# A change to a kernel

A Trainium2 kernel in Tile for eight cores. Each change is traced through the code before it is run; then its result is given, and at the end why.

## The inputs

From the reference program:

~~~python
kernel_name = 'mk_decoder_preln_d1_seqx_r4_251c52'
~~~

The reference program's inputs, by name, type and shape, before any split over the cores:

~~~text
x: bfloat16 [4, 1024, 256]
ctx_1024: bfloat16 [4, 77, 256]
L0_attn_qkv_w: bfloat16 [768, 256]
L0_attn_qkv_b: bfloat16 [768]
L0_attn_proj_w: bfloat16 [256, 256]
L0_attn_proj_b: bfloat16 [256]
L0_xattn_Wk: bfloat16 [256, 256]
L0_xattn_Wv: bfloat16 [256, 256]
L0_xattn_bv: bfloat16 [256]
L0_xattn_Wq: bfloat16 [256, 256]
L0_xattn_bq: bfloat16 [256]
L0_xattn_Wo: bfloat16 [256, 256]
L0_xattn_bo: bfloat16 [256]
L0_ffn_norm_weight: bfloat16 [256]
L0_ffn_router_w: bfloat16 [8, 256]
L0_ffn_router_b: bfloat16 [8]
L0_ffn_fc1_w: bfloat16 [8, 1024, 256]
L0_ffn_fc1_b: bfloat16 [8, 1024]
L0_ffn_fc2_w: bfloat16 [8, 256, 1024]
L0_ffn_fc2_b: bfloat16 [8, 256]
~~~

## The kernel

This version passes the check below. Parts that the changes do not touch are left out, as marked.

~~~python
import numpy as np
import ml_dtypes
import concourse.bass as bass
import concourse.tile as tile
from contextlib import ExitStack
from concourse import mybir
F32 = mybir.dt.float32
BF = mybir.dt.bfloat16
FH = mybir.dt.float16
AF = mybir.ActivationFunctionType
OP = mybir.AluOpType
AX = mybir.AxisListType
# ... lines 13 to 20 stand in the diff
    return {
        "x": (b, None, None),
        "ctx_1024": (b, None, None),
# ... lines 24 to 26 left out
def _tables():
    inv = (1.0 / np.float32(10000.0) ** (np.arange(0, 16, 2, dtype=np.float32) / np.float32(16))).astype(np.float32)
    fr = np.arange(1024).astype(np.float32)[:, None] * inv[None, :]
    emb = np.concatenate([fr, fr], -1)
    sgn = np.where(np.arange(16) % 2 == 0, -1.0, 1.0).astype(np.float32)
    cos = np.cos(emb)
# ... lines 33 to 37 left out
    for half in range(2):
        a, b = half * 512 + own, (1 - half) * 512 + oth
        res.append(np.concatenate([np.tile(m[i].T, (8, 1)) for i in (a, b) for m in (cos, sin)], 1))
    return np.ascontiguousarray(np.stack(res).astype(np.float16))
def _u16(a, dt):
    return np.ascontiguousarray(np.asarray(a).astype(dt)).view(np.uint16)
def kernel(tc: tile.TileContext, ins: dict, outs: list) -> None:
# ... lines 45 to 48 left out
    with ExitStack() as es:
        cpool = es.enter_context(tc.sbuf_pool(name="consts", bufs=1))
        wpool = es.enter_context(tc.sbuf_pool(name="work", bufs=2))
        epool = es.enter_context(tc.sbuf_pool(name="exps", bufs=3))
        ps1 = es.enter_context(ExitStack())
        pp = ps1.enter_context(tc.psum_pool(name="ps", bufs=2))
        pq = ps1.enter_context(tc.psum_pool(name="pq", bufs=1))
        nc.scalar.preload_act_table_set("natural_log_exp_and_others")
        def bank3(name, shape, dt):
            return pp.tile(shape, dt, name=name, tag="S")
        def bank1(name, shape, dt, tag):
            return pq.tile(shape, dt, name=name, tag=tag)
        idx = np.arange(128)
        perm = np.zeros((128, 128))
        perm[idx ^ 1, idx] = 1.0
        me = ((idx // 16) % 2 == 0).astype(np.float32)[:, None]
        ce = np.concatenate([_u16(np.eye(128), bf), _u16(perm, bf), _u16(np.eye(128), np.float16),
# ... lines 66 to 83 stand in the diff
        pid = nc.sync.partition_id()
        half = pid % 2
# ... lines 86 to 88 left out
        xo = x_d[0, bass.ds(half * 512, 512), :].rearrange("(a S t) d -> S a (t d)", a=16, S=8)
        nc.sync.dma_start(out=x_sb[:, 0:4, :].rearrange("p t d -> p (t d)"), in_=xo)
        wq_sb = cpool.tile([128, 6, 256], BF, name="wq_sb", tag="tH")
        nc.sync.dma_start(out=wq_sb[:], in_=ins["L0_attn_qkv_w"][:, :].rearrange("(i p) d -> p i d", p=128))
        tab = cpool.tile([128, 4, 512], FH, name="tab")
# ... lines 94 to 100 left out
        I_bf, P_bf, I_h = cet[:, 0:128], cet[:, 128:256], cet[:, 256:384].bitcast(FH)
# ... lines 102 to 105 left out
        for hh in range(2):
            nc.sync.dma_start(out=vrow[2 * hh:2 * hh + 2, :, 0:16],
                              in_=qb[512 + 128 * hh:640 + 128 * hh].rearrange("(j q d) -> q j d", j=4, q=2))
        wp_sb = cpool.tile([128, 2, 256], BF, name="wp_sb")
        nc.sync.dma_start(out=wp_sb[:], in_=ins["L0_attn_proj_w"][:, :].rearrange("(i p) d -> p i d", p=128))
        pb_b = cpool.tile([128, 256], BF, name="pb_b")
        nc.sync.dma_start(out=pb_b[:], in_=ins["L0_attn_proj_b"][:].unsqueeze(0).to_broadcast([128, 256]))
        w1_sb = cpool.tile([128, 8, 256], BF, name="w1_sb", tag="tC")
        nc.sync.dma_start(out=w1_sb[:], in_=ins["L0_ffn_fc1_w"][0, :, :].rearrange("(i p) d -> p i d", p=128))
        w2_sb = cpool.tile([128, 2, 1024], BF, name="w2_sb", tag="tD")
        nc.sync.dma_start(out=w2_sb[:], in_=ins["L0_ffn_fc2_w"][0, :, :].rearrange("(i p) d -> p i d", p=128))
        clt = cpool.tile([128, NCL], BF, name="clt")
        nc.sync.dma_start(out=clt[:], in_=cl_d[:, :])
        o = 0
# ... lines 120 to 130 stand in the diff
        for n in ("Wk", "Wv", "Wq", "Wo"):
            xw[n] = cpool.tile([128, 2, 257], BF, name="x" + n)
            nc.sync.dma_start(out=xw[n][:, :, 0:256], in_=ins["L0_xattn_" + n][:, :].rearrange("(i p) d -> p i d", p=128))
        xrow = cpool.tile([2, 2, 128], BF, name="xrow")
        nc.sync.dma_start(out=xrow[0:1], in_=ins["L0_xattn_bq"][:].unsqueeze(0).rearrange("a (i p) -> a i p", p=128))
        nc.sync.dma_start(out=xrow[1:2], in_=ins["L0_xattn_bv"][:].unsqueeze(0).rearrange("a (i p) -> a i p", p=128))
        bo_row = cpool.tile([1, 256], BF, name="bo_row")
        nc.sync.dma_start(out=bo_row[:], in_=ins["L0_xattn_bo"][:].unsqueeze(0))
        nw_row = cpool.tile([2, 128], BF, name="nw_row")
# ... lines 140 to 145 stand in the diff
        nc.sync.dma_start(out=b1_sb[:], in_=ins["L0_ffn_fc1_b"][:, :].rearrange("e (f p) -> (e f) p", p=128))
        b2_sb = cpool.tile([8, 256], BF, name="b2_sb")
        nc.sync.dma_start(out=b2_sb[:], in_=ins["L0_ffn_fc2_b"][:, :])
# ... lines 149 to 165 left out
        order.enter_context(tc.manual_schedule(engines={mybir.EngineType.PE}))
# ... lines 167 to 182 left out
        for dh in range(2):
# ... lines 184 to 205 left out
        def ln_stats(src, dst):
            st = wpool.tile([128, 6], F32, name="bnst")
            nc.vector.bn_stats(out=st[:], in_=src)
            nc.vector.bn_aggr(out=dst, in_=st[:])
# ... lines 210 to 219 left out
        def ln1_t(hb):
            if hb == 0:
                pt = bank3("pxt", [128, 2, 512], FH)
            else:
                pt = bank1("pxt1", [128, 2, 512], FH, "O")
# ... lines 225 to 232 left out
        def rope_a(which, hh, ti, tag="M"):
# ... lines 234 to 238 left out
            t1 = wpool.tile([128, 512], FH, name="t1")
            nc.vector.scalar_tensor_tensor(out=t1[:], in0=a[:], scalar=bcol[:, bi:bi + 1], in1=tab[:, 2 * ti, :], op0=OP.add, op1=OP.mult)
            rst[which, hh, ti] = t1
        def rope_b(which, hh, ti, early=False, tag="M"):
            col, bi = (0, hh) if which == "q" else (256, 2 + hh)
            c0 = col + 128 * hh
            t1 = rst[which, hh, ti]
            r = bank1("pr2", [128, 512], F32, tag)
            for dh in range(2):
                nc.tensor.matmul(r[:], lhsT=WR[:, dh, c0:c0 + 128], rhs=xT[ti][:, dh, :], start=(dh == 0), stop=(dh == 1))
            t2 = wpool.tile([128, 512], FH, name="t2")
            if early:
                rb = wpool.tile([128, 512], FH, name="rb")
                nc.scalar.activation(rb[:], r[:], AF.Identity, bias=bcol[:, 4 + bi:5 + bi])
                nc.vector.tensor_tensor(out=t2[:], in0=rb[:], in1=tab[:, 2 * ti + 1, :], op=OP.mult)
            else:
                nc.vector.scalar_tensor_tensor(out=t2[:], in0=r[:], scalar=bcol[:, 4 + bi:5 + bi], in1=tab[:, 2 * ti + 1, :], op0=OP.add, op1=OP.mult)
            if which == "q":
# ... lines 257 to 267 stand in the diff
            pv = bank1("pv", [128, 2, 256], F32, tag)
            for k in range(2):
                kt = kt2 * 2 + k
                for dh in range(2):
                    nc.tensor.matmul(pv[:, k, :], lhsT=xT[kt // 4][:, dh, (kt % 4) * 128:(kt % 4 + 1) * 128], rhs=WT[:, dh, 512:768],
                                     start=(dh == 0), stop=(dh == 1))
            dst, src = vaug[:, kt2 * 2:kt2 * 2 + 2, :, 0:16], pv[:].rearrange("p k (h d) -> p k h d", d=16)
            if eng is nc.scalar:
                nc.scalar.copy(dst, src)
            else:
                nc.vector.tensor_copy(dst, src)
# ... lines 279 to 285 left out
        AT = [[cpool.tile([128, 256], BF, name=f"AT{qc}{qd}") for qd in range(4)] for qc in range(2)]
# ... lines 287 to 299 left out
        def emit_pv(g, e):
            done = []
            for k in range(2):
                for u, (qc, hh, par, kp, j) in enumerate(groups[g]):
                    kt = 2 * kp + k
                    qd = 2 * hh + par
# ... lines 306 to 310 left out
                    if kt == 7 and j == 3:
                        done.append((qc, qd))
            for qc, qd in done:
                finish_quad(qc, qd)
        def finish_quad(qc, qd):
            ot = wpool.tile([128, 8, 32], F32, name="ot")
            nc.vector.transpose(ot[:].rearrange("p a b -> p (a b)"), ohalf[0][:, qd % 2, :])
            rr = rall[qc][:, qd, :]
            nc.vector.reciprocal(rr, ot[:, :, 16])
            an = anorm[qd % 2]
            nc.vector.tensor_tensor(out=an[:, :, 0:16], in0=ot[:, :, 0:16], in1=rr.unsqueeze(2).to_broadcast([128, 8, 16]), op=OP.mult)
# ... lines 322 to 328 stand in the diff
                for qd in range(4):
                    hh, par = qd // 2, qd % 2
                    src = wp_sb[:, f, 128 * hh:128 * hh + 128].rearrange("p (j q d) -> p j q d", q=2, d=16)[:, :, par, :]
                    nc.gpsimd.tensor_copy(wpad[:, f, qd, :, 0:16], src)
        def side_wp1(f):
            p = bank1("pwp", [128, 4, 128], BF, "M")
            for qd in range(4):
                nc.tensor.transpose(p[:, qd, :], wpad[:, f, qd, :, :].rearrange("p a b -> p (a b)"), I_bf)
            nc.vector.tensor_copy(WPT[:, :, f * 128:(f + 1) * 128], p[:])
        xst = {}
        def side_x012():
# ... lines 340 to 348 left out
            ctxT = cpool.tile([128, 2, 77], BF, name="ctxT")
            nc.vector.tensor_copy(ctxT[:], p[:, 8:164].rearrange("p (a b) -> p a b", a=2)[:, :, 0:77])
# ... lines 351 to 354 left out
            xst["cols"], xst["ctxT"], xst["woT"] = cols, ctxT, woT
            xst["B"] = cpool.tile([128, 2, 257], FH, name="Bm")
            xst["CT"] = cpool.tile([128, 2, 256], FH, name="CT")
        def side_x3(m):
# ... lines 359 to 365 stand in the diff
            for m in range(2):
# ... lines 367 to 378 stand in the diff
        def side_x5():
            p = bank1("px5", [128, 2, 256], F32, "M")
            for m in range(2):
                for e in range(2):
                    nc.tensor.matmul(p[:, m, :], lhsT=xw["Wv"][:, e, m * 128:(m + 1) * 128], rhs=xst["woT"][:, e, :], start=(e == 0), stop=(e == 1))
            nc.vector.tensor_copy(xst["CT"][:], p[:])
        def side_x7():
            p = bank1("px7", [77, 256], F32, "M")
            for k in range(2):
                nc.tensor.matmul(p[:], lhsT=xst["ctxT"][:, k, :], rhs=xst["CT"][:, k, :], start=(k == 0), stop=False)
            nc.tensor.matmul(p[:], lhsT=ONE_h[0:1, 0:77], rhs=xst["brow"][:], start=False, stop=True)
# ... lines 390 to 394 left out
        def side_w1(q4):
            p = bank1("pw1", [128, 4, 128], BF, "M")
            dh, fq = q4 // 2, q4 % 2
# ... lines 398 to 400 left out
        def side_w2(q4):
            p = bank1("pw2", [128, 2, 256], BF, "M")
            for k in range(2):
                f = q4 * 2 + k
                for h in range(2):
                    nc.tensor.transpose(p[:, k, h * 128:(h + 1) * 128], w2_sb[:, h, f * 128:(f + 1) * 128], I_bf)
            nc.vector.tensor_copy(mine2[:, q4 * 2:q4 * 2 + 2, :], p[:])
        def exchange(dst, src, **pat):
            with tc.collective(replica_groups=GROUPS, shared_outs=[dst], sems=1) as cc:
                (recv,) = cc.sems
                inc = cc.remote_dma_broadcast_einops(dst, src, remote_sem=recv, **pat)
                cc.wait_inc(recv, inc, acquire=[dst])
# ... lines 413 to 426 stand in the diff
            p = bank1("pvb", [128, 4], BF, "M")
            nc.tensor.transpose(p[:], vrow[:].rearrange("p a b -> p (a b)"), I_bf[0:4, 0:4])
            vcol = cpool.tile([128, 4], BF, name="vcol")
            nc.vector.tensor_copy(vcol[:], p[:])
            xst["vcol"] = vcol
        def side_vb1():
            p = bank1("pvb2", [128, 256], F32, "M")
            for qd in range(4):
                nc.tensor.matmul(p[:], lhsT=xst["vcol"][:, qd:qd + 1].to_broadcast([128, 128]), rhs=WPT[:, qd, :], start=(qd == 0), stop=(qd == 3))
            pbe = cpool.tile([128, 256], F32, name="pbe")
# ... lines 437 to 490 stand in the diff
        def t_et(qc):
            pe = bank1("pet", [77, 256], FH, "M")
            for k in range(2):
                nc.tensor.transpose(pe[:, k * 128:(k + 1) * 128], st["es", qc][:, k, :], I_h)
            esT = cpool.tile([77, 256], FH, name=f"esT{qc}")
# ... lines 496 to 537 stand in the diff
            ex = cpool.tile([128, 2, 8], F32, name=f"ex{qc}")
            nc.scalar.activation(ex[:], lg[:], AF.Exp)
# ... lines 540 to 555 stand in the diff
            0: [lambda: proj_v(2, nc.vector)], 1: [lambda: proj_v(3, nc.vector)], 2: [side_wt1],
            3: [lambda: rope_a("q", 1, 0)], 4: [lambda: rope_b("q", 1, 0), side_wp0],
            5: [lambda: rope_a("k", 1, 0)], 6: [lambda: rope_b("k", 1, 0)],
            7: [lambda: rope_a("k", 1, 1)], 8: [lambda: rope_b("k", 1, 1)],
            9: [lambda: side_w1(0)], 10: [lambda: side_w1(1)], 11: [lambda: side_w1(2)], 12: [lambda: side_w1(3), ex1],
# ... lines 561 to 569 stand in the diff
        proj_v(0, nc.scalar, "M")
        ln1_t(1)
        proj_v(1, nc.scalar, "M")
        rope_a("k", 0, 1, "M")
        rope_b("k", 0, 1, True, "O")
        for g in range(len(groups)):
            n = len(groups[g])
            e = epool.tile([128, 3, 2, 256], BF, name="e")
            nc.scalar.activation(e[:, 0:n, :, :], stiles[g][:, 0:n, :, :], AF.Exp, bias=-SHIFT, scale=0.25)
# ... lines 579 to 583 left out
                emit_pv(g, e)
            for f in side.pop(g, []):
# ... lines 586 to 637 stand in the diff
            for k in range(t):
                nc.tensor.matmul(ppos[:, t, :], lhsT=ONE_bf, rhs=M[:, k, :], start=False, stop=(k == t - 1))
        pos1 = cpool.tile([128, 4, 8], F32, name="pos1")
        nc.vector.scalar_tensor_tensor(out=pos1[:], in0=ppos[:], scalar=1.0, in1=M[:], op0=OP.add, op1=OP.mult)
        sel = cpool.tile([128, 4, 8, CAP], FH, name="sel", tag="tI")
        selw = cpool.tile([128, 4, 8, CAP], FH, name="selw", tag="tH")
# ... lines 644 to 652 stand in the diff
        nc.vector.tensor_reduce(out=gs[:], in_=gm[:], axis=AX.X, op=OP.add)
        nc.vector.tensor_scalar(out=gs[:], in0=gs[:], scalar1=1e-9, scalar2=None, op0=OP.max)
# ... lines 655 to 672 stand in the diff
        wgtT = cpool.tile([8, 4, 128], BF, name="wgtT")
        nc.vector.tensor_copy(wgtT[:], pwt[:])
        Y = cpool.tile([CAP, 8, 256], FH, name="Y", tag="tA")
        accs = [None, None]
        def ffn_h(e):
            ph = ph_pool.tile([128, 2, 512], F32, name="ph")
# ... lines 679 to 685 stand in the diff
            H = wpool.tile([128, 8, CAP], BF, name="H")
            nc.scalar.activation(H[:], hb[:], AF.Gelu)
            return H
        def ffn_y(e, H):
# ... lines 690 to 703 stand in the diff
                accs[1] = pm("acc1", [128, 2, 256], F32, "C")
                for a in accs:
                    nc.tensor.matmul(a[:].rearrange("p a b -> p (a b)"), lhsT=ONE_bf[0:1, :], rhs=zrow[:], start=True, stop=False)
                for t in range(4):
                    nc.tensor.matmul(accs[t // 2][:, t % 2, :], lhsT=wgtT[:, t, :], rhs=b2_sb[:], start=False, stop=False)
            for t in range(4):
                nc.tensor.matmul(accs[t // 2][:, t % 2, :], lhsT=selT[:, t, e, :], rhs=Y[:, e, :], start=False, stop=(e == 7 and t % 2 == 1))
# ... lines 711 to 718 stand in the diff
                if e >= 2:
                    combine(e - 2)
# ... lines 721 to 723 left out
        combine(7)
        fin = cpool.tile([128, 4, 256], BF, name="fin", tag="tC")
# ... lines 726 to 732 stand in the diff
                cc.wait_inc(cc.sems[t], inc, acquire=[allf[t][:]])
        for t in range(4):
            nc.sync.dma_start(out=ov[:, :, t, :], in_=allf[t][:])
~~~

## The check

Each version is built for the chip and then run in the instruction-level simulator with its race detector on. The run must end, and the outputs must be finite and agree with the reference within bounds. A version can fail by a data race, a semaphore race, a deadlock, NaN or inf, wrong values, a read of memory that it has not written, or a refusal by the build. The simulator fills memory that was never written with NaN and refuses most reads of bytes that still belong to an earlier tile. Tile gives a tile its slot at its first write; tiles of one tag take their slots in the order in which the code first writes them, while other ready work may be reordered; a deadlock over slots is found when the kernel is built. The race detector takes semaphore waits and drains, with what follows from them, as order. Queue order serves between TensorE's matmuls and transposes, except in the row-tile case below; on another engine it does not order a compute instruction's write after an earlier compute instruction's read, whatever the distance. It also counts as data races, when nothing orders them, two engines on one PSUM bank and 32-partition quadrant, reads included; two matmuls from different row tiles of one tiling mode into one bank and quadrant; and two Pool instructions in which different Q7 cores both read or both write the same 16 partitions, the cores being counted from each operand's start partition. A wait on an engine's compute instruction covers its earlier compute instructions. Most reads of SBUF or PSUM bytes last written under another tensor's name are refused, padding included.

## Change 1, to the kernel above

~~~diff
--- before.py
+++ after.py
@@ -13,8 +13,9 @@
 GROUPS = [list(range(8))]
 CAP = 96
 SHIFT = 64.0
-NIT = 6
-LSPAN = 32.0
+NIT = 5
+T1 = [-32.0, -24.0, -16.0, -12.0, -9.0, -7.0, -6.0, -5.0, -4.25, -3.5, -3.0, -2.5, -2.0, -1.5, -1.0, -0.5]
+XW = 272
 def input_shard_spec():
     b = ("core_a", "core_b")
     e = ("core_a", "core_b", "hbm")
@@ -66,18 +67,21 @@
                              _u16(me, np.float32), _u16(1 - me, np.float32)], 1)
         NCE = ce.shape[1]
         ce_d = nc.inline_tensor(ce.view(bf), name="const_early")
-        steps = [LSPAN * 16.0 ** -(k + 1) for k in range(NIT)]
-        offs = np.stack([(idx // 8) * st for st in steps], 1)
-        ck = np.zeros((128, NIT))
-        for k in range(NIT - 1):
-            ck[:, k] = -steps[k] + offs[:, k + 1]
-        thr0 = -LSPAN + offs[:, 0:1]
-        strow = np.concatenate([np.full((128, 16), st) for st in steps], 1)
+        t1 = np.array(T1)
+        wid = np.append(t1[1:], 0.0) - t1
+        thr0 = t1[idx // 8][:, None]
+        d_lo = np.append(0.0, t1[1:] - t1[:-1])
+        d_w = np.append(0.0, wid[1:] - wid[:-1])
+        offs = np.stack([(idx // 8) * 16.0 ** -k for k in range(1, NIT)], 1)
+        ck = np.stack([-16.0 ** -k + (offs[:, k] if k < NIT - 1 else 0.0 * idx) for k in range(1, NIT)], 1)
+        strow = np.concatenate([np.tile(np.concatenate([d_lo, d_w])[None, :], (128, 1))] +
+                               [np.full((128, 16), 16.0 ** -k) for k in range(1, NIT)], 1)
+        mth = (idx[:, None] // 8 == np.arange(16)[None, :]).astype(np.float32)
         cl = np.concatenate([
             _u16(np.ones((128, 128)), bf), _u16(idx[:, None] < idx[None, :], bf), _u16(np.ones((128, 128)), np.float16),
             _u16(np.tile(np.arange(1, CAP + 1)[None, :], (128, 1)), np.float16),
-            _u16(idx[:, None] // 8 == np.arange(16)[None, :], np.float16),
-            _u16(thr0, np.float32), _u16(ck, np.float32), _u16(strow, np.float32), _u16(np.eye(128), np.float32)], 1)
+            _u16(mth, np.float16), _u16(-0.5 * mth, np.float16),
+            _u16(thr0, np.float32), _u16(offs[:, 0:1], np.float32), _u16(ck, np.float32), _u16(strow, np.float32), _u16(np.eye(128), np.float32)], 1)
         NCL = cl.shape[1]
         cl_d = nc.inline_tensor(cl.view(bf), name="const_late")
         tab_d = nc.inline_tensor(_tables(), name="rope_tab")
@@ -120,11 +124,11 @@
         ONE_bf, U_bf, ONE_h = clt[:, 0:128], clt[:, 128:256], clt[:, 256:384].bitcast(FH)
         IOTA = clt[:, 384:384 + CAP].bitcast(FH)
         o = 384 + CAP
-        MTH = clt[:, o:o + 16].bitcast(FH)
-        clf = clt[:, o + 16:].bitcast(F32)
-        THR0, CK = clf[:, 0:1], clf[:, 1:1 + NIT]
-        STROW = clf[:, 1 + NIT:1 + NIT + 16 * NIT]
-        I_f = clf[:, 1 + 17 * NIT:1 + 17 * NIT + 128]
+        MTH, MTHN = clt[:, o:o + 16].bitcast(FH), clt[:, o + 16:o + 32].bitcast(FH)
+        clf = clt[:, o + 32:].bitcast(F32)
+        THR0, OFF1, CK = clf[:, 0:1], clf[:, 1:2], clf[:, 2:1 + NIT]
+        STROW = clf[:, 1 + NIT:1 + NIT + 16 * (NIT + 1)]
+        I_f = clf[:, 1 + NIT + 16 * (NIT + 1):1 + NIT + 16 * (NIT + 1) + 128]
         ctx_sb = cpool.tile([77, 256], BF, name="ctx_sb")
         nc.sync.dma_start(out=ctx_sb[:], in_=ins["ctx_1024"][0, :, :])
         xw = {}
@@ -140,6 +144,8 @@
         nc.sync.dma_start(out=nw_row[:], in_=ins["L0_ffn_norm_weight"][:].rearrange("(i p) -> i p", p=128))
         rw_sb = cpool.tile([8, 256], BF, name="rw_sb")
         nc.sync.dma_start(out=rw_sb[:], in_=ins["L0_ffn_router_w"][:, :])
+        nw8 = cpool.tile([8, 256], BF, name="nw8")
+        nc.sync.dma_start(out=nw8[:], in_=ins["L0_ffn_norm_weight"][:].unsqueeze(0).to_broadcast([8, 256]))
         rb_b = cpool.tile([128, 8], BF, name="rb_b")
         nc.sync.dma_start(out=rb_b[:], in_=ins["L0_ffn_router_b"][:].unsqueeze(0).to_broadcast([128, 8]))
         b1_sb = cpool.tile([64, 128], BF, name="b1_sb")
@@ -257,11 +263,11 @@
                 qr = wpool.tile([128, 512], FH, name="qr")
                 nc.vector.tensor_tensor(out=qr[:], in0=t1[:], in1=t2[:], op=OP.add)
                 for par in range(2):
-                    q = cpool.tile([128, 512], FH, name=f"q{hh}{par}")
+                    q = cpool.tile([128, 512], FH, name=f"q{hh}{par}", tag=f"tQ{hh}{par}")
                     (nc.vector if par == 0 else nc.gpsimd).tensor_scalar(out=q[:], in0=qr[:], scalar1=(ME if par == 0 else MO), scalar2=None, op0=OP.mult)
                     Qm[(hh, par)] = q
             else:
-                k = cpool.tile([128, 512], FH, name=f"k{hh}{ti}")
+                k = cpool.tile([128, 512], FH, name=f"k{hh}{ti}", tag=f"tK{hh}{ti}")
                 nc.vector.tensor_tensor(out=k[:], in0=t1[:], in1=t2[:], op=OP.add)
                 KT[(hh, ti)] = k
         def proj_v(kt2, eng, tag="M"):
@@ -322,7 +328,7 @@
             nc.vector.transpose(AT[qc][qd][:], an[:].rearrange("p a b -> p (a b)"))
         WPT = cpool.tile([128, 4, 256], BF, name="WPT")
         G = cpool.tile([128, 2, 77], FH, name="G")
-        Grow = cpool.tile([1, 77], FH, name="Grow")
+        Growb = cpool.tile([128, 77], F32, name="Growb")
         VO = cpool.tile([77, 256], FH, name="VO")
         def side_wp0():
             for f in range(2):
@@ -359,7 +365,11 @@
             p = bank1("px3", [128, 257], F32, "M")
             for e in range(2):
                 nc.tensor.matmul(p[:], lhsT=xw["Wk"][:, e, m * 128:(m + 1) * 128], rhs=xw["Wq"][:, e, :], start=(e == 0), stop=(e == 1))
-            nc.vector.tensor_copy(xst["B"][:, m, :], p[:])
+            bm = cpool.tile([128, 1], F32, name=f"bm{m}")
+            nc.vector.tensor_reduce(out=bm[:], in_=p[:, 0:256], axis=AX.X, op=OP.add)
+            nc.vector.tensor_scalar(out=bm[:], in0=bm[:], scalar1=1.0 / 256.0, scalar2=None, op0=OP.mult)
+            nc.vector.tensor_scalar(out=xst["B"][:, m, 0:256], in0=p[:, 0:256], scalar1=bm[:], scalar2=None, op0=OP.subtract)
+            nc.vector.tensor_copy(xst["B"][:, m, 256:257], p[:, 256:257])
         def side_x4():
             B, ctxT = xst["B"], xst["ctxT"]
             p = bank1("px4", [128, 512], F32, "M")
@@ -367,12 +377,12 @@
                 for k in range(2):
                     nc.tensor.matmul(p[:, m * 77:m * 77 + 77], lhsT=B[:, k, m * 128:(m + 1) * 128], rhs=ctxT[:, k, :], start=(k == 0), stop=(k == 1))
             for k in range(2):
-                nc.tensor.matmul(p[0:1, 154:231], lhsT=B[:, k, 256:257], rhs=ctxT[:, k, :], start=(k == 0), stop=(k == 1))
+                nc.tensor.matmul(p[:, 154:231], lhsT=B[:, k, 256:257].to_broadcast([128, 128]), rhs=ctxT[:, k, :], start=(k == 0), stop=(k == 1))
             for e in range(2):
                 nc.tensor.matmul(p[0:1, 256:512], lhsT=xst["cols"][:, 2 * e + 1:2 * e + 2], rhs=xst["woT"][:, e, :], start=(e == 0), stop=False)
             nc.tensor.matmul(p[0:1, 256:512], lhsT=ONE_bf[0:1, 0:1], rhs=bo_row[:], start=False, stop=True)
             nc.vector.tensor_copy(G[:], p[:, 0:154].rearrange("p (a b) -> p a b", a=2))
-            nc.vector.tensor_copy(Grow[:], p[0:1, 154:231])
+            nc.vector.tensor_copy(Growb[:], p[:, 154:231])
             brow = cpool.tile([1, 256], FH, name="brow")
             nc.vector.tensor_copy(brow[:], p[0:1, 256:512])
             xst["brow"] = brow
@@ -413,14 +423,24 @@
         nwc = cpool.tile([128, 2], F32, name="nwc")
         rwT = cpool.tile([128, 2, 8], FH, name="rwT")
         b1T = cpool.tile([128, 64], F32, name="b1T")
+        def side_cols0():
+            rw32 = cpool.tile([8, 256], F32, name="rw32")
+            rwm = cpool.tile([8, 1], F32, name="rwm")
+            nc.vector.tensor_tensor(out=rw32[:], in0=rw_sb[:], in1=nw8[:], op=OP.mult)
+            nc.vector.tensor_reduce(out=rwm[:], in_=rw32[:], axis=AX.X, op=OP.add)
+            nc.vector.tensor_scalar(out=rwm[:], in0=rwm[:], scalar1=1.0 / 256.0, scalar2=None, op0=OP.mult)
+            rwc = cpool.tile([8, 256], FH, name="rwc")
+            nc.vector.tensor_scalar(out=rwc[:], in0=rw32[:], scalar1=rwm[:], scalar2=None, op0=OP.subtract)
+            xst["rwc"] = rwc
         def side_cols():
             p = bank1("pc", [128, 96], BF, "M")
+            pf = p[:].bitcast(FH)
             nc.tensor.transpose(p[:, 0:2], nw_row[:], I_bf[0:2, 0:2])
             for i in range(2):
-                nc.tensor.transpose(p[:, 8 + 8 * i:16 + 8 * i], rw_sb[:, i * 128:(i + 1) * 128], I_bf[0:8, 0:8])
+                nc.tensor.transpose(pf[:, 8 + 8 * i:16 + 8 * i], xst["rwc"][:, i * 128:(i + 1) * 128], I_h[0:8, 0:8])
             nc.tensor.transpose(p[:, 32:96], b1_sb[:], I_bf[0:64, 0:64])
             nc.vector.tensor_copy(nwc[:], p[:, 0:2])
-            nc.vector.tensor_copy(rwT[:], p[:, 8:24].rearrange("p (a b) -> p a b", b=8))
+            nc.vector.tensor_copy(rwT[:], pf[:, 8:24].rearrange("p (a b) -> p a b", b=8))
             nc.vector.tensor_copy(b1T[:], p[:, 32:96])
         xb = cpool.tile([128, 4, 256], F32, name="xb", tag="tI")
         def side_vb0():
@@ -437,54 +457,62 @@
             nc.vector.tensor_tensor(out=pbe[:], in0=p[:], in1=pb_b[:], op=OP.add)
             for i in range(4):
                 nc.gpsimd.tensor_tensor(out=xb[:, i, :], in0=x_sb[:, i, :], in1=pbe[:], op=OP.add)
-        x2r = [cpool.tile([128, 2, 256], F32, name=f"x2r{qc}", tag=f"tC{qc}") for qc in range(2)]
+        x2r = [cpool.tile([128, 2, XW], F32, name=f"x2r{qc}") for qc in range(2)]
         xh3 = [cpool.tile([128, 2, 256], FH, name=f"xh3{qc}") for qc in range(2)]
-        lp = [cpool.tile([128, 2, 8], F32, name=f"lp{qc}") for qc in range(2)]
         vals = cpool.tile([128, 2, 256], F32, name="vals", tag="tB1")
         st = {}
-        def tail_tags(qc):
-            return ("M", "M") if qc == 0 else ("M", "O")
-        def t_proj(qc, k):
+        def t_tiles(qc):
+            st["x1", qc] = cpool.tile([128, 2, 256], F32, name=f"x1{qc}", tag=("tC", "tD")[qc])
+            st["x1h", qc] = cpool.tile([128, 2, 256], FH, name=f"x1h{qc}", tag=f"u{qc}")
+            st["mv2", qc] = cpool.tile([128, 2, 2], F32, name=f"mv2{qc}")
+        def t_pmm(qc, k, p):
+            for qd in range(4):
+                nc.tensor.matmul(p, lhsT=AT[qc][qd][:, k * 128:(k + 1) * 128], rhs=WPT[:, qd, :], start=(qd == 0), stop=(qd == 3))
+        def t_x1h(qc, k, p):
+            nc.vector.tensor_tensor(out=st["x1h", qc][:, k, :], in0=p, in1=xb[:, 2 * qc + k, :], op=OP.add)
+        def t_x1(qc, k, p):
+            x1 = st["x1", qc]
+            nc.vector.tensor_tensor(out=x1[:, k, :], in0=p, in1=xb[:, 2 * qc + k, :], op=OP.add)
+            ln_stats(x1[:, k, :], st["mv2", qc][:, k, :])
+        def t_proj0(k):
             if k == 0:
-                st["x1", qc] = cpool.tile([128, 2, 256], F32, name=f"x1{qc}", tag=("tC", "tD")[qc])
-                st["mv2", qc] = cpool.tile([128, 2, 2], F32, name=f"mv2{qc}")
-            x1, mv2 = st["x1", qc], st["mv2", qc]
-            p = bank1("pproj", [128, 256], F32, tail_tags(qc)[k])
-            for qd in range(4):
-                nc.tensor.matmul(p[:], lhsT=AT[qc][qd][:, k * 128:(k + 1) * 128], rhs=WPT[:, qd, :], start=(qd == 0), stop=(qd == 3))
-            nc.vector.tensor_tensor(out=x1[:, k, :], in0=p[:], in1=xb[:, 2 * qc + k, :], op=OP.add)
-            ln_stats(x1[:, k, :], mv2[:, k, :])
+                t_tiles(0)
+            p = bank1("pproj", [128, 256], F32, "M")
+            t_pmm(0, k, p[:])
+            t_x1h(0, k, p[:])
+            t_x1(0, k, p[:])
         def t_ln2(qc):
             rs2 = cpool.tile([128, 2], F32, name=f"rs2{qc}")
             nc.scalar.activation(rs2[:], st["mv2", qc][:, :, 1], AF.Ln, bias=EPS1)
             nc.scalar.activation(rs2[:], rs2[:], AF.Exp, scale=-0.5)
             st["rs2", qc] = rs2
         def t_xt2(qc):
-            xh2 = cpool.tile([128, 2, 256], FH, name=f"xh2{qc}", tag=f"u{qc}")
             xT2 = cpool.tile([128, 2, 256], FH, name=f"xT2{qc}", tag=f"v{qc}")
             pt = bank1("pxt2", [128, 2, 256], FH, "M")
-            mv2, rs2 = st["mv2", qc], st["rs2", qc]
-            for k in range(2):
-                nc.vector.tensor_scalar(out=xh2[:, k, :], in0=st["x1", qc][:, k, :], scalar1=mv2[:, k, 0:1], scalar2=rs2[:, k:k + 1],
-                                        op0=OP.subtract, op1=OP.mult)
+            for k in range(2):
                 for dh in range(2):
-                    nc.tensor.transpose(pt[:, dh, k * 128:(k + 1) * 128], xh2[:, k, dh * 128:(dh + 1) * 128], I_h)
-            nc.vector.tensor_copy(xT2[:], pt[:])
+                    nc.tensor.transpose(pt[:, dh, k * 128:(k + 1) * 128], st["x1h", qc][:, k, dh * 128:(dh + 1) * 128], I_h)
+            if qc == 0:
+                nc.vector.tensor_copy(xT2[:], pt[:])
+            else:
+                nc.scalar.copy(xT2[:], pt[:])
             st["xT2", qc] = xT2
         def t_sc(qc):
-            ps = bank1("psx", [128, 2, 128], F32, tail_tags(qc)[1])
+            ps = bank1("psx", [128, 2, 128], F32, "M" if qc == 0 else "O")
             xT2 = st["xT2", qc]
             for k in range(2):
                 for dh in range(2):
-                    nc.tensor.matmul(ps[:, k, 0:77], lhsT=xT2[:, dh, k * 128:(k + 1) * 128], rhs=G[:, dh, :], start=(dh == 0), stop=False)
-                nc.tensor.matmul(ps[:, k, 0:77], lhsT=ONE_h[0:1, :], rhs=Grow[:], start=False, stop=True)
+                    nc.tensor.matmul(ps[:, k, 0:77], lhsT=xT2[:, dh, k * 128:(k + 1) * 128], rhs=G[:, dh, :], start=(dh == 0), stop=(dh == 1))
+            sb = cpool.tile([128, 2, 77], F32, name=f"sb{qc}")
+            for k in range(2):
+                nc.vector.scalar_tensor_tensor(out=sb[:, k, :], in0=ps[:, k, 0:77], scalar=st["rs2", qc][:, k:k + 1], in1=Growb[:], op0=OP.mult, op1=OP.add)
             mx = cpool.tile([128, 2], F32, name=f"mx{qc}")
-            nc.vector.tensor_reduce(out=mx[:], in_=ps[:, :, 0:77], axis=AX.X, op=OP.max)
+            nc.vector.tensor_reduce(out=mx[:], in_=sb[:], axis=AX.X, op=OP.max)
             nc.vector.tensor_scalar(out=mx[:], in0=mx[:], scalar1=-1.0 / 16.0, scalar2=None, op0=OP.mult)
             es_t = cpool.tile([128, 2, 77], FH, name=f"es{qc}")
             ssum = cpool.tile([128, 2], F32, name=f"ssum{qc}")
             for k in range(2):
-                nc.scalar.activation(es_t[:, k, :], ps[:, k, 0:77], AF.Exp, bias=mx[:, k:k + 1], scale=1.0 / 16.0, accum_out=ssum[:, k:k + 1])
+                nc.scalar.activation(es_t[:, k, :], sb[:, k, :], AF.Exp, bias=mx[:, k:k + 1], scale=1.0 / 16.0, accum_out=ssum[:, k:k + 1])
             rsum = cpool.tile([128, 2], F32, name=f"rsum{qc}")
             nc.vector.reciprocal(rsum[:], ssum[:])
             st["es", qc], st["rsum", qc] = es_t, rsum
@@ -496,42 +524,47 @@
             nc.vector.tensor_copy(esT[:], pe[:])
             st["esT", qc] = esT
         def t_x2(qc):
-            x2 = cpool.tile([128, 2, 256], F32, name=f"x2{qc}", tag=("tA", "tB0")[qc])
-            p = bank1("px8", [128, 2, 256], F32, tail_tags(qc)[1])
+            x2 = cpool.tile([128, 2, XW], F32, name=f"x2{qc}", tag=("tA", "tA1")[qc])
+            x2h = cpool.tile([128, 2, 256], FH, name=f"x2h{qc}", tag=f"u{qc}")
+            p = bank1("px8", [128, 2, 256], F32, "M" if qc == 0 else "O")
             for k in range(2):
                 nc.tensor.matmul(p[:, k, :], lhsT=st["esT", qc][:, k * 128:(k + 1) * 128], rhs=VO[:], start=True, stop=True)
-            for k in range(2):
-                nc.vector.scalar_tensor_tensor(out=x2[:, k, :], in0=p[:, k, :], scalar=st["rsum", qc][:, k:k + 1],
-                                               in1=st["x1", qc][:, k, :], op0=OP.mult, op1=OP.add)
-            exchange(x2r[qc][:], x2[:], rearrange="R (S a) t d -> S (R a) t d")
+            for dst in (x2h, x2):
+                for k in range(2):
+                    nc.vector.scalar_tensor_tensor(out=dst[:, k, 0:256], in0=p[:, k, :], scalar=st["rsum", qc][:, k:k + 1],
+                                                   in1=st["x1", qc][:, k, :], op0=OP.mult, op1=OP.add)
+            st["x2", qc], st["x2h", qc] = x2, x2h
         def t_ln3(qc):
+            x2 = st["x2", qc]
             mv3 = cpool.tile([128, 2, 2], F32, name=f"mv3{qc}")
             rs3 = cpool.tile([128, 2], F32, name=f"rs3{qc}")
             for k in range(2):
-                ln_stats(x2r[qc][:, k, :], mv3[:, k, :])
+                ln_stats(x2[:, k, 0:256], mv3[:, k, :])
             nc.scalar.activation(rs3[:], mv3[:, :, 1], AF.Ln, bias=EPS2, scale=1.0 + 1e-5)
             nc.scalar.activation(rs3[:], rs3[:], AF.Exp, scale=-0.5)
-            st["mv3", qc], st["rs3", qc] = mv3, rs3
+            nc.gpsimd.tensor_copy(x2[:, :, 264:265], mv3[:, :, 0:1])
+            nc.gpsimd.tensor_copy(x2[:, :, 265:266], rs3[:].unsqueeze(2))
+            st["rs3", qc] = rs3
         def t_xt3(qc):
-            mv3, rs3 = st["mv3", qc], st["rs3", qc]
             pt = bank1("pxt3", [128, 2, 256], FH, "M")
             for k in range(2):
-                nc.vector.tensor_scalar(out=xh3[qc][:, k, :], in0=x2r[qc][:, k, :], scalar1=mv3[:, k, 0:1], scalar2=rs3[:, k:k + 1],
-                                        op0=OP.subtract, op1=OP.mult)
                 for dh in range(2):
-                    nc.tensor.transpose(pt[:, dh, k * 128:(k + 1) * 128], xh3[qc][:, k, dh * 128:(dh + 1) * 128], I_h)
-            xT3 = cpool.tile([128, 2, 256], FH, name=f"xT3{qc}", tag=f"u{qc}")
-            for dh in range(2):
-                nc.vector.tensor_scalar(out=xT3[:, dh, :], in0=pt[:, dh, :], scalar1=nwc[:, dh:dh + 1], scalar2=None, op0=OP.mult)
+                    nc.tensor.transpose(pt[:, dh, k * 128:(k + 1) * 128], st["x2h", qc][:, k, dh * 128:(dh + 1) * 128], I_h)
+            xT3 = cpool.tile([128, 2, 256], FH, name=f"xT3{qc}", tag=f"v{qc}")
+            if qc == 0:
+                nc.vector.tensor_copy(xT3[:], pt[:])
+            else:
+                nc.scalar.copy(xT3[:], pt[:])
             st["xT3", qc] = xT3
         def t_lg(qc):
             xT3 = st["xT3", qc]
-            pl = bank1("pl", [128, 2, 8], F32, tail_tags(qc)[1])
+            pl = bank1("pl", [128, 2, 8], F32, "M" if qc == 0 else "O")
             for k in range(2):
                 for dh in range(2):
                     nc.tensor.matmul(pl[:, k, :], lhsT=xT3[:, dh, k * 128:(k + 1) * 128], rhs=rwT[:, dh, :], start=(dh == 0), stop=(dh == 1))
             lg = cpool.tile([128, 2, 8], F32, name=f"lg{qc}")
-            nc.vector.tensor_tensor(out=lg[:], in0=pl[:], in1=rb_b[:].unsqueeze(1).to_broadcast([128, 2, 8]), op=OP.add)
+            for k in range(2):
+                nc.vector.scalar_tensor_tensor(out=lg[:, k, :], in0=pl[:, k, :], scalar=st["rs3", qc][:, k:k + 1], in1=rb_b[:], op0=OP.mult, op1=OP.add)
             lm = cpool.tile([128, 2], F32, name=f"lm{qc}")
             nc.vector.tensor_reduce(out=lm[:], in_=lg[:], axis=AX.X, op=OP.max)
             nc.vector.tensor_tensor(out=lg[:], in0=lg[:], in1=lm[:].unsqueeze(2).to_broadcast([128, 2, 8]), op=OP.subtract)
@@ -540,16 +573,25 @@
             ls = cpool.tile([128, 2], F32, name=f"ls{qc}")
             nc.vector.tensor_reduce(out=ls[:], in_=ex[:], axis=AX.X, op=OP.add)
             nc.scalar.activation(ls[:], ls[:], AF.Ln)
-            nc.vector.tensor_tensor(out=lp[qc][:], in0=lg[:], in1=ls[:].unsqueeze(2).to_broadcast([128, 2, 8]), op=OP.subtract)
+            lrep = cpool.tile([128, 2, 16, 8], F32, name=f"lrep{qc}", tag=("lrep", "tK00")[qc])
+            nc.vector.tensor_tensor(out=lrep[:], in0=lg[:].unsqueeze(2).to_broadcast([128, 2, 16, 8]),
+                                    in1=ls[:].unsqueeze(2).unsqueeze(3).to_broadcast([128, 2, 16, 8]), op=OP.subtract)
+            st["lrep", qc] = lrep
         def t_send(qc):
-            lrep = cpool.tile([128, 2, 16, 8], F32, name=f"lrep{qc}", tag=f"v{qc}")
-            nc.vector.tensor_copy(lrep[:], lp[qc][:].unsqueeze(2).to_broadcast([128, 2, 16, 8]))
+            lrep = st["lrep", qc]
             p = bank1("plr", [128, 2, 128], F32, "M")
             for k in range(2):
                 nc.tensor.transpose(p[:, k, :], lrep[:, k, :, :].rearrange("p a b -> p (a b)"), I_f)
-            lt = cpool.tile([128, 256], F32, name=f"lt{qc}")
+            lt = cpool.tile([128, 256], F32, name=f"lt{qc}", tag=("lt", "tK01")[qc])
             nc.vector.tensor_copy(lt[:], p[:].rearrange("p a b -> p (a b)"))
             exchange(vals[:, qc, :], lt[:], rearrange="R (g S) c -> S (g R) c")
+            nc.gpsimd.tensor_copy(st["x2", qc][:, :, 256:264], lrep[:, :, 0, :])
+            exchange(x2r[qc][:], st["x2", qc][:], rearrange="R (S a) t d -> S (R a) t d")
+        def t_norm(qc):
+            for k in range(2):
+                (nc.vector if qc == 0 else nc.gpsimd).tensor_scalar(
+                    out=xh3[qc][:, k, :], in0=x2r[qc][:, k, 0:256], scalar1=x2r[qc][:, k, 264:265], scalar2=x2r[qc][:, k, 265:266],
+                    op0=OP.subtract, op1=OP.mult)
         ex1 = lambda: exchange(w1all[:], mine1[:].rearrange("p a b -> p (a b)"), repeat="R p f -> S p R f")
         ex2 = lambda: exchange(w2all[:], mine2[:].rearrange("p a b -> p (a b)"), repeat="R p f -> S p R f")
         side = {
@@ -561,9 +603,9 @@
             13: [lambda: side_w2(0)], 14: [lambda: side_w2(1)], 15: [lambda: side_w2(2)], 16: [lambda: side_w2(3), ex2],
             17: [lambda: side_wp1(0), side_vb0], 18: [lambda: side_wp1(1)], 19: [side_vb1], 20: [side_x012],
             21: [lambda: side_x3(0)], 22: [lambda: side_x3(1)],
-            23: [lambda: t_proj(0, 0)], 24: [lambda: t_proj(0, 1)], 25: [side_x4, lambda: t_ln2(0)], 26: [side_x5], 27: [side_x7],
-            28: [lambda: t_xt2(0)], 29: [side_cols], 30: [lambda: t_sc(0)], 33: [lambda: t_et(0)], 35: [lambda: t_x2(0)],
-            37: [lambda: t_ln3(0)], 38: [lambda: t_xt3(0)], 40: [lambda: t_lg(0)], 42: [lambda: t_send(0)],
+            23: [lambda: t_proj0(0), side_cols0], 24: [lambda: t_proj0(1)], 25: [side_x4, lambda: t_ln2(0)], 26: [side_x5], 27: [side_x7],
+            28: [lambda: t_xt2(0)], 29: [side_cols], 30: [lambda: t_sc(0)], 33: [lambda: t_et(0)], 34: [lambda: t_x2(0)],
+            35: [lambda: t_ln3(0)], 36: [lambda: t_xt3(0)], 37: [lambda: t_lg(0)], 41: [lambda: t_send(0)],
         }
         emit_s(0)
         emit_s(1)
@@ -586,52 +628,83 @@
                 f()
         assert not side
         order.close()
-        t_proj(1, 0)
-        t_proj(1, 1)
-        for f in (t_ln2, t_xt2, t_sc, t_et, t_x2, t_ln3, t_xt3, t_lg, t_send):
+        pj = bank3("pproj1", [128, 2, 512], F32)
+        t_tiles(1)
+        for k in range(2):
+            t_pmm(1, k, pj[:, k, 0:256])
+        for k in range(2):
+            t_x1h(1, k, pj[:, k, 0:256])
+        t_xt2(1)
+        for k in range(2):
+            t_x1(1, k, pj[:, k, 0:256])
+        for f in (t_ln2, t_sc, t_et, t_x2, t_xt3, t_ln3, t_lg, t_send):
             f(1)
+        t_norm(0)
         ps1.close()
         ps2 = es.enter_context(ExitStack())
         ph_pool = ps2.enter_context(tc.psum_pool(name="ph", bufs=2))
         pm_pool = ps2.enter_context(tc.psum_pool(name="pm", bufs=1))
         def pm(name, shape, dt, tag):
             return pm_pool.tile(shape, dt, name=name, tag=tag)
-        lo = cpool.tile([128, 1], F32, name="lo0")
-        nc.vector.memset(lo[:], -LSPAN)
+        def small(name):
+            return wpool.tile([128, 1], F32, name=name)
+        tall = cpool.tile([128, 8], F32, name="tall")
+        junk = cpool.tile([128, 256], BF, name="junk", tag="tK10")
+        junka = cpool.tile([128, 256], BF, name="junka", tag="tK11")
+        junk16 = cpool.tile([128, 16], BF, name="junk16")
+        wck = cpool.tile([128, NIT - 1], F32, name="wck")
+        tmine = cpool.tile([128, 1], F32, name="tmine")
+        counting = es.enter_context(ExitStack())
+        counting.enter_context(nc.allow_low_precision(reason="counts of at most 256 are exact in fp16"))
         thr = THR0
-        junk = cpool.tile([128, 512], BF, name="junk")
-        junk16 = cpool.tile([128, 16], BF, name="junk16")
         for k in range(NIT):
-            cnt = wpool.tile([128, 1], FH, name="cnt")
-            nc.vector.tensor_scalar(out=junk[:], in0=vals[:].rearrange("p a b -> p (a b)"), scalar1=thr, scalar2=None, op0=OP.is_ge, op1=OP.add, accum_out=cnt[:])
+            cnt = wpool.tile([128, 2], FH, name="cnt")
+            nc.vector.tensor_scalar(out=junk[:], in0=vals[:, 0, :], scalar1=thr, scalar2=None, op0=OP.is_ge, op1=OP.add, accum_out=cnt[:, 0:1])
+            nc.scalar.activation(junka[:], vals[:, 1, :], AF.Sign, bias=thr, scale=-1.0, accum_out=cnt[:, 1:2])
             pc = pm("pcnt", [128, 16], F32, "A")
-            nc.tensor.matmul(pc[:], lhsT=cnt[:].to_broadcast([128, 128]), rhs=MTH, start=True, stop=True)
-            tmp = wpool.tile([128, 1], F32, name="tmp")
-            nc.vector.tensor_tensor(out=tmp[:], in0=lo[:], in1=CK[:, k:k + 1], op=OP.add)
-            lom = wpool.tile([128, 1], F32, name="lom")
-            nc.vector.tensor_scalar(out=lom[:], in0=lo[:], scalar1=-steps[k], scalar2=None, op0=OP.add)
-            nn = wpool.tile([128, 1], F32, name="nn")
-            nc.vector.scalar_tensor_tensor(out=junk16[:], in0=pc[:], scalar=511.5, in1=STROW[:, 16 * k:16 * k + 16],
-                                           op0=OP.is_ge, op1=OP.mult, accum_out=nn[:])
-            lo2 = wpool.tile([128, 1], F32, name="lo2")
-            if k < NIT - 1:
-                th2 = wpool.tile([128, 1], F32, name="th2")
-                nc.vector.tensor_tensor(out=th2[:], in0=nn[:], in1=tmp[:], op=OP.add)
-                thr = th2[:]
-            nc.vector.tensor_tensor(out=lo2[:], in0=nn[:], in1=lom[:], op=OP.add)
-            lo = lo2
-        tmine = cpool.tile([128, 1], F32, name="tmine")
-        nc.vector.tensor_copy(tmine[:], lo[:])
-        tall = cpool.tile([128, 8], F32, name="tall")
+            nc.tensor.matmul(pc[:], lhsT=cnt[:, 0:1].to_broadcast([128, 128]), rhs=MTH, start=True, stop=False)
+            nc.tensor.matmul(pc[:], lhsT=cnt[:, 1:2].to_broadcast([128, 128]), rhs=MTHN, start=False, stop=True)
+            lim = 511.5 - 8 * 128
+            if k == 0:
+                d, w = small("d"), cpool.tile([128, 1], F32, name="w")
+                lo = small("lo")
+                nc.vector.scalar_tensor_tensor(out=junk16[:], in0=pc[:], scalar=lim, in1=STROW[:, 16:32], op0=OP.is_ge, op1=OP.mult, accum_out=d[:])
+                nc.vector.tensor_scalar(out=w[:], in0=d[:], scalar1=float(T1[1] - T1[0]), scalar2=None, op0=OP.add)
+                d = small("d")
+                nc.vector.scalar_tensor_tensor(out=junk16[:], in0=pc[:], scalar=lim, in1=STROW[:, 0:16], op0=OP.is_ge, op1=OP.mult, accum_out=d[:])
+                nc.vector.tensor_scalar(out=lo[:], in0=d[:], scalar1=float(T1[0]), scalar2=None, op0=OP.add)
+                th = small("th")
+                nc.vector.scalar_tensor_tensor(out=th[:], in0=OFF1, scalar=w[:], in1=lo[:], op0=OP.mult, op1=OP.add)
+                nc.vector.tensor_scalar(out=wck[:], in0=CK, scalar1=w[:], scalar2=None, op0=OP.mult)
+                thr = th[:]
+            else:
+                d = small("d")
+                nc.vector.scalar_tensor_tensor(out=junk16[:], in0=pc[:], scalar=lim, in1=STROW[:, 16 + 16 * k:32 + 16 * k], op0=OP.is_ge, op1=OP.mult, accum_out=d[:])
+                if k < NIT - 1:
+                    tmp, lom = small("tmp"), small("lom")
+                    nc.vector.tensor_tensor(out=tmp[:], in0=lo[:], in1=wck[:, k - 1:k], op=OP.add)
+                    nc.vector.scalar_tensor_tensor(out=lom[:], in0=w[:], scalar=-16.0 ** -k, in1=lo[:], op0=OP.mult, op1=OP.add)
+                    th = small("th")
+                    nc.vector.scalar_tensor_tensor(out=th[:], in0=d[:], scalar=w[:], in1=tmp[:], op0=OP.mult, op1=OP.add)
+                    lo = small("lo")
+                    nc.vector.scalar_tensor_tensor(out=lo[:], in0=d[:], scalar=w[:], in1=lom[:], op0=OP.mult, op1=OP.add)
+                    thr = th[:]
+                else:
+                    tmp = small("tmp")
+                    nc.vector.tensor_tensor(out=tmp[:], in0=lo[:], in1=wck[:, k - 1:k], op=OP.add)
+                    nc.vector.scalar_tensor_tensor(out=tmine[:], in0=d[:], scalar=w[:], in1=tmp[:], op0=OP.mult, op1=OP.add)
+            if k == 1:
+                t_norm(1)
+        counting.close()
         exchange(tall[:], tmine[:], repeat="R p f -> S p (R f)")
         M = cpool.tile([128, 4, 8], BF, name="M")
         prob = cpool.tile([128, 4, 8], F32, name="prob")
         for qc in range(2):
-            nc.scalar.activation(prob[:, 2 * qc:2 * qc + 2, :], lp[qc][:], AF.Exp)
+            nc.scalar.activation(prob[:, 2 * qc:2 * qc + 2, :], x2r[qc][:, :, 256:264], AF.Exp)
         gdum = cpool.tile([128, 1], F32, name="gdum")
         nc.scalar.activation(gdum[:], prob[:, 3, 0:1], AF.Gelu)
         for qc in range(2):
-            nc.vector.tensor_tensor(out=M[:, 2 * qc:2 * qc + 2, :], in0=lp[qc][:], in1=tall[:].unsqueeze(1).to_broadcast([128, 2, 8]), op=OP.is_ge)
+            nc.vector.tensor_tensor(out=M[:, 2 * qc:2 * qc + 2, :], in0=x2r[qc][:, :, 256:264], in1=tall[:].unsqueeze(1).to_broadcast([128, 2, 8]), op=OP.is_ge)
         ppos = pm("ppos", [128, 4, 8], F32, "A")
         for t in range(4):
             nc.tensor.matmul(ppos[:, t, :], lhsT=U_bf, rhs=M[:, t, :], start=True, stop=(t == 0))
@@ -644,9 +717,11 @@
         selT = cpool.tile([CAP, 4, 8, 128], FH, name="selT", tag="tG")
         def one_hot(eng, t, e):
             eng.tensor_scalar(out=sel[:, t, e, :], in0=IOTA, scalar1=pos1[:, t, e:e + 1], scalar2=None, op0=OP.is_equal)
-        for t in range(4):
-            for e in range(4):
-                one_hot(nc.vector, t, e)
+        def sel_pair(q):
+            for t in range(4):
+                for e in (2 * q, 2 * q + 1):
+                    one_hot(nc.vector, t, e)
+        sel_pair(0)
         gm = cpool.tile([128, 4, 8], F32, name="gm")
         nc.gpsimd.tensor_tensor(out=gm[:], in0=prob[:], in1=M[:], op=OP.mult)
         gs = cpool.tile([128, 4], F32, name="gs")
@@ -655,18 +730,17 @@
         nc.vector.reciprocal(gs[:], gs[:])
         wgt = cpool.tile([128, 4, 8], F32, name="wgt")
         nc.vector.tensor_tensor(out=wgt[:], in0=gm[:], in1=gs[:].unsqueeze(2).to_broadcast([128, 4, 8]), op=OP.mult)
-        xeT = [cpool.tile([128, 2, 4 * CAP], FH, name=f"xeT{q}") for q in range(2)]
+        xeT = [cpool.tile([128, 2, 2 * CAP], FH, name=f"xeT{q}", tag=f"tQ{q // 2}{q % 2}") for q in range(4)]
         def gather(q):
+            pg = pm("pg", [128, 2, 256], F32, "D")
             for dh in range(2):
-                pg = pm("pg", [128, 4 * CAP], F32, "B" if dh == 0 else "C")
                 for t in range(4):
-                    nc.tensor.matmul(pg[:], lhsT=xh3[t // 2][:, t % 2, dh * 128:(dh + 1) * 128],
-                                     rhs=sel[:, t, 4 * q:4 * q + 4, :].rearrange("p a b -> p (a b)"), start=(t == 0), stop=(t == 3))
-                nc.scalar.activation(xeT[q][:, dh, :], pg[:], AF.Copy, scale=nwc[:, dh:dh + 1])
+                    nc.tensor.matmul(pg[:, dh, 0:2 * CAP], lhsT=xh3[t // 2][:, t % 2, dh * 128:(dh + 1) * 128],
+                                     rhs=sel[:, t, 2 * q:2 * q + 2, :].rearrange("p a b -> p (a b)"), start=(t == 0), stop=(t == 3))
+            for dh in range(2):
+                nc.scalar.activation(xeT[q][:, dh, :], pg[:, dh, 0:2 * CAP], AF.Copy, scale=nwc[:, dh:dh + 1])
         gather(0)
-        for t in range(4):
-            for e in range(4, 8):
-                one_hot(nc.gpsimd if e == 7 else nc.vector, t, e)
+        sel_pair(1)
         pwt = pm("pwt", [8, 4, 128], F32, "A")
         for t in range(4):
             nc.tensor.transpose(pwt[:, t, :], wgt[:, t, :], I_f)
@@ -679,7 +753,7 @@
             for f in range(8):
                 for dh in range(2):
                     nc.tensor.matmul(ph[:, f // 4, (f % 4) * CAP:(f % 4 + 1) * CAP], lhsT=w1all[:, e, dh * 1024 + f * 128:dh * 1024 + (f + 1) * 128],
-                                     rhs=xeT[e // 4][:, dh, (e % 4) * CAP:(e % 4 + 1) * CAP], start=(dh == 0), stop=(dh == 1))
+                                     rhs=xeT[e // 2][:, dh, (e % 2) * CAP:(e % 2 + 1) * CAP], start=(dh == 0), stop=(dh == 1))
             hb = wpool.tile([128, 8, CAP], BF, name="hb")
             nc.vector.tensor_tensor(out=hb[:].rearrange("p (a b) c -> p a b c", a=2), in0=ph[:, :, 0:4 * CAP].rearrange("p a (b c) -> p a b c", c=CAP),
                                     in1=b1T[:, e * 8:e * 8 + 8].rearrange("p (a b) -> p a b", a=2).unsqueeze(3).to_broadcast([128, 2, 4, CAP]), op=OP.add)
@@ -690,14 +764,14 @@
             py = pm("py", [CAP, 256], F32, "D")
             for f in range(8):
                 nc.tensor.matmul(py[:], lhsT=H[:, f, :], rhs=w2all[:, e, f * 256:(f + 1) * 256], start=(f == 0), stop=(f == 7))
-            nc.vector.tensor_copy(Y[:, e, :], py[:])
+            nc.scalar.copy(Y[:, e, :], py[:])
         def sel_t(e):
             for t in range(4):
                 nc.vector.tensor_scalar(out=selw[:, t, e, :], in0=IOTA, scalar1=pos1[:, t, e:e + 1], scalar2=wgt[:, t, e:e + 1], op0=OP.is_equal, op1=OP.mult)
             pst = pm("pst", [CAP, 4, 128], FH, "A")
             for t in range(4):
                 nc.tensor.transpose(pst[:, t, :], selw[:, t, e, :], I_h)
-            nc.vector.tensor_copy(selT[:, :, e, :], pst[:])
+            nc.scalar.copy(selT[:, :, e, :], pst[:])
         def combine(e):
             if e == 0:
                 accs[0] = pm("acc0", [128, 2, 256], F32, "B")
@@ -711,8 +785,10 @@
         prev = None
         for e in range(8):
             H = ffn_h(e)
-            if e == 0:
-                gather(1)
+            if e % 2 == 0 and e < 6:
+                gather(e // 2 + 1)
+                if e < 4:
+                    sel_pair(e // 2 + 2)
             sel_t(e)
             if prev is not None:
                 ffn_y(*prev)
@@ -726,7 +802,7 @@
         allf = [cpool.tile([128, 8, 256], BF, name=f"allf{t}", tag=("tI", "tH", "tE", "tF")[t]) for t in range(4)]
         ov = out.rearrange("b s d -> (b s) d").rearrange("(p S t) d -> p S t d", S=8, t=4)
         for t in range(4):
-            nc.vector.tensor_tensor(out=fin[:, t, :], in0=accs[t // 2][:, t % 2, :], in1=x2r[t // 2][:, t % 2, :], op=OP.add)
+            nc.vector.tensor_tensor(out=fin[:, t, :], in0=accs[t // 2][:, t % 2, :], in1=x2r[t // 2][:, t % 2, 0:256], op=OP.add)
         with tc.collective(replica_groups=GROUPS, shared_outs=[a[:] for a in allf], sems=4) as cc:
             for t in range(4):
                 inc = cc.remote_dma_broadcast_einops(allf[t][:], fin[:, t, :], remote_sem=cc.sems[t], repeat="R p f -> S p R f")
~~~

### Trace

1. The diff in order, without judgement.
 - Constants: `NIT` 6 to 5, `T1`, `XW = 272`; `thr0`, `ck`, `strow` rebuilt, `offs` column and `MTHN` added; slices of `clt` follow.
 - `nw8` [8,256] loaded. `q`/`k` get tags `tQ..`, `tK..`.
 - `Grow` becomes `Growb` [128,77]; `side_x3` centres `B`; `side_x4` broadcasts its last column.
 - `side_cols0` centres the router weights; `side_cols` transposes them through `pf`.
 - Tail: `x1h`, `x2h` in tag `u`; `xT2`, `xT3` in `v`; `x2` is [128,2,272] in `tA`/`tA1`; `x2r` is [128,2,272], untagged; log-probabilities, mean and rs3 ride in `x2`.
 - `t_send` makes two exchanges; `t_norm` forms `xh3` after receipt. Schedule moved.
 - `pj` in tag `S`; the count loop is split between VectorE and ScalarE.
 - `xeT` in four pieces in `tQ..`; `pg` in tag `D`; `sel_pair`; two evacuations move to ScalarE.

2. Constants. Does the packing match the slices? At NIT = 5, thr0 1 + offs 1 + ck 4 = 6 columns, and `STROW` starts at 1 + 5 = 6. `strow` is 32 + 4·16 = 96 = 16·(NIT+1), so `I_f` starts at 102 and is 128 wide. `clf` starts at bf16 column 480 + 32 = 512, a multiple of two, so fp32 alignment holds. This closes.

3. Search arithmetic. `Sign` with `bias=thr, scale=-1.0` gives +1 below the threshold and -1 above it. Over 256 columns, -0.5 times the sum is (above - 128). Eight partitions add to -1024, which matches `lim = 511.5 - 8 * 128`. At k=0, `d_w` sums to the chosen width minus wid[0] = 8, restored by `T1[1] - T1[0]` = 8. At k=1, `STROW[:, 32:48]` holds 1/16 and `wck[:,0]` is w·(-1/16 + off/256), the next offset. At k=4, `STROW[:, 80:96]` holds 16^-4 and `ck[:,3]` = -16^-4, so `tmine` is the lower end. Both sums are at most 256 in magnitude, exact in fp16, and the accumulation sits inside `allow_low_precision`. This closes.

4. Small tiles. Is a slot of two taken while still read? At k=0 the first `d` is last read by `w`, the second by `lo`; `lo` of k=0 is read at k=1 before the slot of two comes round at k=2. `w` and `wck` are in `cpool`, written once. No cycle.

5. Centring. `x1h` is uncentred. `B` has rows of mean zero over its 256 columns, so each column of `G` sums to zero over the model dimension and the mean of x1 drops out. `rs2` multiplies afterwards and `Growb` adds the bias part. `t_ln2(0)` at 25 precedes `t_sc(0)` at 30. Likewise `rwc` is centred after multiplication by `nw8`, and `t_lg` multiplies by rs3. For qc=1 the order `t_xt3, t_ln3, t_lg` has rs3 ready. Algebra closes.

6. PSUM. `px4`: every group in the bank finishes before the next `start`, so cleared bits do no harm, as the Trainium skill's PSUM page describes for the zero region. `p[:, 154:231]` now covers 128 partitions, all read by `Growb`. `pg` holds two sequential groups at byte offsets 0 and 1024 of one 2 KiB bank. `pj` asks for two banks in a tag whose score tiles, [128,3,2,256] by the slicing of `stiles`, hold three if they are F32. The `pf` view writes columns 8 to 24 as fp16 under the same tile and reads them through the same view. Closes.

7. Tag reuse. `x2h` follows `x1h` in `u`; the transposes that read `x1h` come before `t_x2`. `xT3` follows `xT2` in `v`. `lrep1` takes `tK00` and `lt1` takes `tK01` after `order.close()`, after all score groups; 2·16·8·4 = 1024 bytes equals the 512 fp16 of `k`. `xeT` takes 768 bytes in `tQ`, after the queries. `py` and `pg` alternate in `D` in program order. No wait cycle appears.

8. The widened `x2`. Who writes each of its 272 columns under that name?
 - `nc.vector.scalar_tensor_tensor(out=dst[:, k, 0:256]` writes 0 to 255 for k = 0, 1.
 - `nc.gpsimd.tensor_copy(x2[:, :, 264:265], mv3[:, :, 0:1])` writes 264.
 - `nc.gpsimd.tensor_copy(x2[:, :, 265:266], rs3[:].unsqueeze(2))` writes 265.
 - `nc.gpsimd.tensor_copy(st["x2", qc][:, :, 256:264], lrep[:, :, 0, :])` writes 256 to 263.

 That covers 0 to 265. Columns 266 to 271, six fp32 or 24 bytes per row and 48 bytes per partition, have no writer.

9. Are they read? `exchange(x2r[qc][:], st["x2", qc][:], rearrange="R (S a) t d -> S (R a) t d")` passes the whole tile as the source, and `d` runs over all 272 columns. The DMA therefore reads columns 266 to 271 on every core for qc=0 and for qc=1.

10. Could a left-out line fill them? The tile is created inside `t_x2` by `x2 = cpool.tile([128, 2, XW], F32, ...)`, whose body is fully printed, and the handle travels only through `st["x2", qc]`, used in `t_ln3` and `t_send`, also fully printed. No memset appears. An earlier tenant of `tA` would have left bytes under another name, which the check refuses, padding included; with no earlier tenant the bytes were never written and hold NaN. Either way the source read is of bytes this tile did not write.

11. Does it matter that receivers ignore the padding? `x2r` is read at 0:256, 256:264, 264:265 and 265:266 only, so no NaN from the padding would reach an output. The check nevertheless names a read of unwritten memory as a failure, and the DMA source is such a read.

12. Remaining places. `t_norm(0)` reads `x2r[0]` after its exchange, whose `wait_inc(..., acquire=[dst])` orders it. `t_norm(1)` on gpsimd uses SBUF operands only, which is legal. The SBUF total cannot be formed from the printed lines; the untagged `x2r` adds 2·272·4 = 2176 bytes per tile.

13. Weighing. The search, centring, PSUM use and slots close. The one finding holds on every schedule: the first `t_send(0)`, at group 41, broadcasts `x2` with columns 266 to 271 unwritten. A NaN label is the lesser alternative. The forecast is a refused read of memory that `x2` never wrote.

Verdict before the run: it reads memory that it has not written, or goes out of bounds (chance of passing: 11 in 100).

### Result

The version read memory that it had not written, or went out of bounds.

~~~text
concourse.bass_interp.WorkerFailure: Worker process crashed during simulation: 1 (exit code 1), 2 (exit code 1), 4 (exit code 1)
Worker 1 raised RuntimeError: Attempt to read data for sbuf tensor x20_1229 (id: 175) accessed memory that's potentially conflicting with
- xh_222 (line 210, id: 41)
(The other workers' errors are in this exception's `raised`, and on stderr.)
~~~

## Trying a fix

Steps 8 to 10 found it: `x20_1229` (id 175) is `x2` for qc=0, and its unwritten columns 266 to 271 still belong to `xh_222` (id 41), likely the earlier `tA` tenant. The repair tried writes them before the exchange, for both qc, as `x21` has the same gap.

~~~diff
--- before.py
+++ after.py
@@ -534,4 +534,5 @@
                     nc.vector.scalar_tensor_tensor(out=dst[:, k, 0:256], in0=p[:, k, :], scalar=st["rsum", qc][:, k:k + 1],
                                                    in1=st["x1", qc][:, k, :], op0=OP.mult, op1=OP.add)
+            nc.vector.memset(x2[:, :, 266:XW], 0.0)
             st["x2", qc], st["x2h", qc] = x2, x2h
         def t_ln3(qc):
~~~

With 266 to 271 zeroed, columns 0 to 271 of `x2` are all written under its own name before `t_send` reads them, on every core and for both values of qc. The memset adds no tile, so space and tag order stay. It overlaps no other write. The risk left is a second fault later in the search, the new tags or the collectives, which the first failure could have hidden. Chance of passing: 80 in 100.

The patched version passed the check.

The pass confirms that columns 266 to 271 of `x2` were what the check refused; the patched version was not run on a chip. The memset cures the fault: each column sent now has a writer under its own name. It adds one small VectorE write per `qc` and keeps the whole change, padding included. Slicing both sides of the exchange to 266 columns would likely also serve. The run did not test the qc=1 memset alone. Naming `tA` as the shared tag rests on a left-out line, as "likely" in the cause says.

## Why change 1 failed

The deciding rule is the check's: most reads of SBUF or PSUM bytes last written under another tensor's name are refused, padding included, and the source of this exchange is such a read. Before the change `x2` was 256 columns wide and both of its rows were written in full, so sending the whole tile was safe.

A chip would likely not be harmed (not run): stale finite bytes or NaN would land in columns of `x2r` that nothing reads.

The trace in hindsight. The forecast was right. Steps 8 to 10 decided it: they counted the written columns and followed the whole-tile exchange. Step 10 left open whether the padding held another tenant's bytes or NaN; the message settles the former for `x2` of qc=0. The patched version differs from the failing one only in the memset, so its pass settles the search arithmetic, centring, PSUM and tag reuse as far as the check goes.

Step 6's remark that `pj` asks for two banks in a tag whose score tiles hold three carries its own F32 condition, and the lines that would decide it are left out, so it stands as stated. Step 7 is false as worded in "`py` and `pg` alternate in `D`": `gather(0)` and `gather(1)` both take `D` before the first `py`, though each still follows the order of the code.

To carry over. When extra columns are packed into a tile that is sent whole, sum the column ranges that its writers cover and compare with the allocated width: unread padding at the receiver is still read at the sender.
